# A change to a kernel

A Trainium2 kernel in raw Bass for eight cores. Each change is traced through the code before it is run; then its result is given, and at the end why.

## The inputs

From the reference program:

~~~python
kernel_name = 'mk_prb_d1_jaxref_2048_5848e3'
def setup_inputs(seed: int = 0):
    np.random.seed(seed)
    _w = jnp.asarray
    def _L0_attn_setup():
        import jax, jax.numpy as jnp
        import numpy as np
        HIDDEN = 2048
        NUM_HEADS = 16
        HEAD_DIM = HIDDEN // NUM_HEADS
        SCALE = HEAD_DIM ** (-0.5)
        key = jax.random.key(seed)
        ks = jax.random.split(key, 5)
        B, S = (2, 2048)
        init = HIDDEN ** (-0.5)
        return {'hidden_states': jax.random.normal(ks[0], (B, S, HIDDEN), dtype=jnp.float32), 'Wq': jax.random.normal(ks[1], (HIDDEN, HIDDEN), dtype=jnp.float32) * init, 'Wk': jax.random.normal(ks[2], (HIDDEN, HIDDEN), dtype=jnp.float32) * init, 'Wv': jax.random.normal(ks[3], (HIDDEN, HIDDEN), dtype=jnp.float32) * init, 'Wo': jax.random.normal(ks[4], (HIDDEN, HIDDEN), dtype=jnp.float32) * init}
    _L0_attn_in = _L0_attn_setup()
    def _L0_ffn_setup():
        import jax, jax.numpy as jnp
        import numpy as np
        B_, S, D = (4, 4096, 2048)
        OUT = 2048
        E, R = (8, 16)
        ALPHA = 32.0
        SCALING = ALPHA / R
        key = jax.random.key(seed)
        ks = jax.random.split(key, 6)
        x = jax.random.normal(ks[0], (B_, S, D), dtype=jnp.float32)
        W_base = jax.random.normal(ks[1], (OUT, D), dtype=jnp.float32) * D ** (-0.5)
        b_base = jax.random.normal(ks[2], (OUT,), dtype=jnp.float32) * 0.01
        router_W = jax.random.normal(ks[3], (E, D), dtype=jnp.float32) * D ** (-0.5)
        A = jax.random.normal(ks[4], (E, R, D), dtype=jnp.float32) * D ** (-0.5)
        Bw = jax.random.normal(ks[5], (E, OUT, R), dtype=jnp.float32) * 0.02
        return {'x': x, 'W_base': W_base, 'b_base': b_base, 'router_W': router_W, 'A': A, 'Bw': Bw}
    _L0_ffn_in = _L0_ffn_setup()
    _d = {
        "L0_attn_hidden_states": _L0_attn_in["hidden_states"],
        "L0_attn_Wq": _L0_attn_in["Wq"],
        "L0_attn_Wk": _L0_attn_in["Wk"],
        "L0_attn_Wv": _L0_attn_in["Wv"],
        "L0_attn_Wo": _L0_attn_in["Wo"],
        "L0_ffn_W_base": _L0_ffn_in["W_base"],
        "L0_ffn_b_base": _L0_ffn_in["b_base"],
        "L0_ffn_router_W": _L0_ffn_in["router_W"],
        "L0_ffn_A": _L0_ffn_in["A"],
        "L0_ffn_Bw": _L0_ffn_in["Bw"],
    }
    _x0 = _d["L0_attn_hidden_states"]
    _d["L0_attn_hidden_states"] = jax.random.normal(jax.random.fold_in(jax.random.key(seed), 1), (4, 2048, 2048), dtype=_x0.dtype)
    del _x0
    return _d
~~~

## The kernel

This version passes the check below. Parts that the changes do not touch are left out, as marked.

~~~python
import numpy as np
import ml_dtypes
import concourse.bass as bass
import concourse.mybir as mybir
from contextlib import ExitStack
from concourse.bass_utils import run_bass_kernel_spmd
F32 = mybir.dt.float32
BF16 = mybir.dt.bfloat16
AF = mybir.ActivationFunctionType
ALU = mybir.AluOpType
AX = mybir.AxisListType
D = 2048
S = 2048
SO = 1024
H = 16
E = 8
R = 16
NC_ = 16
TW = 256
NX = S // TW
XT = NC_ * TW
NT = S // 128
ER = E * R
AW = ER + E
WC = NC_ * 128
SCALE = 128.0 ** -0.5
SHIFT = -24.0
EPS = 1e-5
LAG = 3
NP = 5
PRO = (("V", 0), ("V", 1), ("V", 2), ("V", 3), ("K", 0), ("Q", 0), ("V", 4), ("V", 5), ("V", 6), ("V", 7), ("K", 1),
       ("Q", 1), ("V", 8), ("V", 9), ("V", 10), ("V", 11), ("K", 2), ("V", 12), ("V", 13), ("V", 14), ("K", 3),
       ("V", 15))
def pro_evicted(m):
    n = sum(kind == "V" for kind, _ in PRO[:m + 1])
    return n, m + 1 - n
def slot_units(h):
    if h < 15:
        units = [("K", s, 16) for s in range(4)] + [("Q", s, 16) for s in range(2)]
        if h < 12:
            units += [("V", 4 * (h % 4) + i, 16) for i in range(4)]
        return units
    return [("A", t, 4) for t in range(8)] + [("B", 0, 16), ("T", 0, 2), ("B", 1, 16)]
def ticks_after(h, t):
    total = sum(u[2] for u in slot_units(h))
    steps = 15 if 12 <= h < 15 else 16
    return min(total, -(-total * (t + 1) // steps))
def units_ending(h, t):
    out, at = [], 0
    before = ticks_after(h, t - 1) if t > 0 else 0
    for i, u in enumerate(slot_units(h)):
        at += u[2]
        if before < at <= ticks_after(h, t):
            out.append(i)
    return out
UNITS_BEFORE = [sum(10 if k < 12 else 6 for k in range(h)) for h in range(16)]
def turn(h, t):
    return 16 * h + t + max(h - 1, 0) + (1 if h >= 1 and t >= 2 else 0)
def sum_turn(h):
    return 16 * (h + 1) + 2 + h if h < 15 else turn(15, 15) + 1
def build():
    nc = bass.Bass("TRN2", target_bir_lowering=False)
    x_d = nc.dram_tensor("x", [NX, 128, NC_, TW], F32, kind="ExternalInput").ap()
    wq_d = nc.dram_tensor("wq", [H, 128, WC], F32, kind="ExternalInput").ap()
    wk_d = nc.dram_tensor("wk", [H, 128, WC], F32, kind="ExternalInput").ap()
    wv_d = nc.dram_tensor("wv", [4, 4, 128, WC], F32, kind="ExternalInput").ap()
    wo_d = nc.dram_tensor("wo", [NC_, 128, WC], F32, kind="ExternalInput").ap()
    wb_d = nc.dram_tensor("wb", [NC_, 128, WC], F32, kind="ExternalInput").ap()
    aw_d = nc.dram_tensor("aw", [128, NC_ * AW], F32, kind="ExternalInput").ap()
    bw_d = nc.dram_tensor("bw", [ER, D], F32, kind="ExternalInput").ap()
    bb_d = nc.dram_tensor("bb", [128, NC_], F32, kind="ExternalInput").ap()
    eye_d = nc.dram_tensor("eye", [128, 128], BF16, kind="ExternalInput").ap()
    y_d = nc.dram_tensor("y", [D, SO], F32, kind="ExternalOutput").ap()
    with ExitStack() as top:
        EC = top.enter_context
        def sb(name, shape, dt):
            return EC(nc.sbuf_tensor(name, shape, dt))
        xn_s = sb("xn_s", [128, NX * XT], BF16)
        attn_s = sb("attn_s", [128, H * SO], BF16)
        v_s = sb("v_s", [128, 2 * NT * 512], BF16)
        w_s = sb("w_s", [128, 8 * WC], BF16)
        k_s = sb("k_s", [128, 2 * S], BF16)
        q_s = sb("q_s", [128, 2 * SO], BF16)
        p_s = sb("p_s", [128, NP * SO], BF16)
        sum_s = sb("sum_s", [128, 2 * SO], BF16)
        rec_s = sb("rec_s", [128, SO], F32)
        aw_s = sb("aw_s", [128, NC_ * AW], BF16)
        bw_s = sb("bw_s", [ER, D], BF16)
        hm_s = sb("hm_s", [128, SO], BF16)
        ht_s = sb("ht_s", [128, SO], BF16)
        eye_s = sb("eye_s", [128, 128], BF16)
        mean_s = sb("mean_s", [128, 128], BF16)
        ones_s = sb("ones_s", [128, 128], BF16)
        comb_s = sb("comb_s", [128, 128], F32)
        r_s = sb("r_s", [128, NT], F32)
        warm_s = sb("warm_s", [128, 1], F32)
        bb_s = sb("bb_s", [128, NC_], F32)
        mx_s = sb("mx_s", [128, 8], F32)
        mk_s = sb("mk_s", [128, 8 * E], F32)
        c_s = sb("c_s", [128, 3], F32)
        sq_s = attn_s[:, 0:2 * XT]
        scr = attn_s[:, 2 * XT:2 * XT + 16 * TW]
        mp_s = scr[:, 0:2 * TW].bitcast(F32)
        sp_s = scr[:, 2 * TW:4 * TW].bitcast(F32)
        ln_s = scr[:, 4 * TW:6 * TW].bitcast(F32)
        mb_s = scr[:, 6 * TW:8 * TW]
        rb_s = scr[:, 8 * TW:16 * TW]
        stg_s = v_s[:, 0:NT * 512].bitcast(F32)
        P0 = EC(nc.psum_tensor("P0", [128, 1024], F32))
        P1 = EC(nc.psum_tensor("P1", [128, 1024], F32))
        PAV = EC(nc.psum_tensor("PAV", [128, 1024], F32))
        PPJ = EC(nc.psum_tensor("PPJ", [128, 1024], F32))
        PS = (P0, P1)
        def bank(b):
            return (P0, P1, PAV, PPJ)[b // 2][:, (b % 2) * 512:(b % 2 + 1) * 512]
        def sem(name):
            return EC(nc.semaphore(name))
        d_x = [sem(f"d_x{i}") for i in range(2 * NX)]
        d_wv = [sem(f"d_wv{i}") for i in range(4)]
        d_wk = [sem(f"d_wk{i}") for i in range(2)]
        d_wq = [sem(f"d_wq{i}") for i in range(2)]
        d_wo = [sem(f"d_wo{i}") for i in range(8)]
        d_xr = [sem(f"d_xr{i}") for i in range(4)]
        d_y = [sem(f"d_y{i}") for i in range(4)]
        d_aw, d_bw, d_bb, d_eye = (sem(n) for n in ("d_aw", "d_bw", "d_bb", "d_eye"))
        s_const, s_mp, s_mean, s_cen, s_sp, s_r, s_kq, s_xn, s_ev, s_rt, s_coll, s_norm, s_y = (
            sem(n) for n in ("s_const", "s_mp", "s_mean", "s_cen", "s_sp", "s_r", "s_kq", "s_xn", "s_ev", "s_rt",
                             "s_coll", "s_norm", "s_y"))
        a_warm, a_sq, a_ln, a_rstd, a_ev, a_turn, a_rec = (
            sem(n) for n in ("a_warm", "a_sq", "a_ln", "a_rstd", "a_ev", "a_turn", "a_rec"))
        t_m1, t_m2, t_s1, t_s2, t_r, t_pro, t_unit, t_sc, t_av, t_sum, t_base, t_y = (
            sem(n) for n in ("t_m1", "t_m2", "t_s1", "t_s2", "t_r", "t_pro", "t_unit", "t_sc", "t_av", "t_sum",
                             "t_base", "t_y"))
        xn4 = xn_s[:].rearrange("p (t c k) -> p t c k", c=NC_, k=TW)
        def xslice(c, s):
            return xn4[:, 2 * s:2 * s + 2, c, :]
        def xtok(c, t):
            o = (t // 2) * XT + c * TW + (t % 2) * 128
            return xn_s[:, o:o + 128]
        def two(ap):
            return ap.rearrange("p (a b) -> p a b", b=TW)
        def wslot(i):
            return w_s[:, i * WC:(i + 1) * WC]
        def wk(h, c):
            return wslot(4 + 2 * (h % 2))[:, c * 128:(c + 1) * 128]
        def wq(h, c):
            return wslot(5 + 2 * (h % 2))[:, c * 128:(c + 1) * 128]
        def wv(c):
            return w_s[:, c * 512:(c + 1) * 512]
        def kbuf(h):
            return k_s[:, (h % 2) * S:(h % 2 + 1) * S]
        def qbuf(h):
            return q_s[:, (h % 2) * SO:(h % 2 + 1) * SO]
        def vbuf(g, t):
            o = ((g % 2) * NT + t) * 512
            return v_s[:, o:o + 512]
        def pbuf(i):
            return p_s[:, (i % NP) * SO:(i % NP + 1) * SO]
        def sumbuf(h):
            return sum_s[:, (h % 2) * SO:(h % 2 + 1) * SO]
        def ybank(u):
            return bank(((7, 6), (0, 1), (2, 3), (4, 5))[u // 2 % 4][u % 2])
        def xres(u):
            return stg_s[:, (u % 4) * 512:(u % 4 + 1) * 512]
        def yout(u):
            return stg_s[:, (4 + u % 4) * 512:(5 + u % 4) * 512]
        block = EC(nc.Block())
        @block.sync
        def _(e):
            e.dma_start(out=eye_s[:], in_=eye_d).then_inc(d_eye, 16)
            e.dma_start(out=bb_s[:], in_=bb_d).then_inc(d_bb, 16)
            for u in range(32):
                j, s = u // 2, u % 2
                if u == 0:
                    e.wait_ge(t_av, 16 * 12)
                if u >= 4:
                    e.wait_ge(s_y, u - 3)
                e.dma_start(out=two(xres(u)), in_=x_d[2 * s:2 * s + 2, :, j, :].rearrange("t p k -> p t k")
                            ).then_inc(d_xr[u % 4], 16)
        @block.gpsimd
        def _(e):
            def load_x(i):
                for half in range(2):
                    o = i * XT + half * (XT // 2)
                    e.dma_start(out=xn_s[:, o:o + XT // 2].rearrange("p (c k) -> p c k", k=TW),
                                in_=x_d[i, :, half * 8:half * 8 + 8, :]).then_inc(d_x[2 * i + half], 16)
            def load_wv(g):
                for part in range(4):
                    e.dma_start(out=wslot(part), in_=wv_d[g, part]).then_inc(d_wv[part], 16)
            def load_wkq(h):
                e.dma_start(out=wslot(4 + 2 * (h % 2)), in_=wk_d[h]).then_inc(d_wk[h % 2], 16)
                e.dma_start(out=wslot(5 + 2 * (h % 2)), in_=wq_d[h]).then_inc(d_wq[h % 2], 16)
            def load_wo(n):
                src = (wb_d, wo_d)[n % 2][n // 2]
                e.dma_start(out=wslot(n % 8), in_=src).then_inc(d_wo[n % 8], 16)
            load_x(0)
            load_x(1)
            load_wv(0)
            load_wkq(0)
            for i in range(2, NX):
                load_x(i)
            load_wkq(1)
            e.dma_start(out=bw_s[:], in_=bw_d).then_inc(d_bw, 16)
            e.dma_start(out=aw_s[:], in_=aw_d).then_inc(d_aw, 16)
            e.wait_ge(t_pro, len(PRO))
            load_wv(1)
            for h in range(2, H):
                if h >= 3:
# ... lines 209 to 228 left out
        def _(e):
            e.memset(mean_s[:], 1.0 / D)
            e.memset(ones_s[:], 1.0)
            e.memset(comb_s[:], 1.0 / 32)
            e.memset(c_s[:, 0:1], SHIFT)
            e.memset(c_s[:, 1:2], EPS)
            e.memset(c_s[:, 2:3], 0.0).then_inc(s_const, 1)
            def xchunks(i, half):
                o = i * XT + half * (XT // 2)
                return xn_s[:, o:o + XT // 2].rearrange("p (c k) -> p c k", k=TW)
            def rows(buf, i):
                return buf[:, i * TW:(i + 1) * TW].unsqueeze(1).to_broadcast([128, NC_ // 2, TW])
            def mean_parts(i):
                e.wait_ge(t_m1, i + 1)
                if i >= 1:
                    e.wait_ge(t_m2, i)
                e.tensor_copy(mp_s, bank(0)[:, 0:TW]).then_inc(s_mp, 1)
            def centre(i):
                e.wait_ge(t_m2, i + 1)
                if i >= 2:
                    e.wait_ge(s_cen, 2 * i - 2)
                e.tensor_copy(mb_s[:, (i % 2) * TW:(i % 2 + 1) * TW], bank(1)[:, 0:TW]).then_inc(s_mean, 1)
                e.wait_ge(s_mean, i + 1)
                for half in range(2):
                    e.tensor_sub(xchunks(i, half), xchunks(i, half), rows(mb_s, i % 2)).then_inc(s_cen, 1)
            def square_parts(i):
                e.wait_ge(t_s1, i + 1)
                if i >= 1:
                    e.wait_ge(t_s2, i)
                e.tensor_copy(sp_s, bank(2)[:, 0:TW]).then_inc(s_sp, 1)
            def by_token(i):
                e.wait_ge(t_r, i + 1)
                e.tensor_copy(r_s[:, 2 * i:2 * i + 2], bank(3)[:, TW:TW + 2]).then_inc(s_r, 1)
            def evict_kq(kind, s):
                m = PRO.index((kind, s))
                e.wait_ge(t_pro, m + 1)
                e.wait_ge(a_rstd, 2 * s + 2)
                dst = kbuf(0) if kind == "K" else qbuf(0)
                e.tensor_mul(dst[:, s * 512:(s + 1) * 512], bank(4 + m % 4), rb_s[:, s * 512:(s + 1) * 512]
                             ).then_inc(s_kq, 1)
            def scale(i):
                e.wait_ge(t_pro, (6, 6, 12, 12, 17, 17, 22, 22)[i])
                e.wait_ge(a_rstd, i + 1)
                e.wait_ge(a_sq, 2 * i + 2)
                e.wait_ge(s_cen, 2 * i + 2)
                for half in range(2):
                    e.tensor_mul(xchunks(i, half), xchunks(i, half), rows(rb_s, i)).then_inc(s_xn, 1)
            mean_parts(0)
            centre(0)
            mean_parts(1)
            centre(1)
            square_parts(0)
            square_parts(1)
            by_token(0)
            by_token(1)
            mean_parts(2)
            evict_kq("K", 0)
            centre(2)
            evict_kq("Q", 0)
            mean_parts(3)
            square_parts(2)
            centre(3)
            scale(0)
            by_token(2)
            mean_parts(4)
            scale(1)
            square_parts(3)
            centre(4)
            mean_parts(5)
            by_token(3)
            evict_kq("K", 1)
            centre(5)
            square_parts(4)
            mean_parts(6)
            evict_kq("Q", 1)
            centre(6)
            scale(2)
            by_token(4)
            scale(3)
            square_parts(5)
            mean_parts(7)
            centre(7)
            by_token(5)
            square_parts(6)
            square_parts(7)
            evict_kq("K", 2)
            by_token(6)
            scale(4)
            scale(5)
            by_token(7)
            evict_kq("K", 3)
            scale(6)
            scale(7)
            def collapse(g):
                h, t = g // 16, g % 16
                e.wait_ge(a_turn, turn(h, t) + 1)
                if t == 0:
                    if h >= 2:
                        e.wait_ge(t_sum, h - 1)
                    e.tensor_copy(sumbuf(h), pbuf(g)).then_inc(s_coll, 1)
                else:
                    e.wait_ge(s_coll, g)
                    e.tensor_add(sumbuf(h), sumbuf(h), pbuf(g)).then_inc(s_coll, 1)
            def normalise(h):
                e.wait_ge(a_rec, h + 1)
                e.wait_ge(t_av, 16 * (h + 1))
                e.tensor_mul(attn_s[:, h * SO:(h + 1) * SO], PAV[:], rec_s[:]).then_inc(s_norm, 1)
            def evict(h, i):
                kind, idx, _ = slot_units(h)[i]
# ... lines 338 to 375 left out
            for u in range(31):
# ... lines 377 to 381 left out
                e.scalar_tensor_tensor(yout(u), ybank(u), bb_s[:, j:j + 1], xres(u),
                                       ALU.add, ALU.add).then_inc(s_y, 1)
            for half in range(2):
                part = slice(half * TW, (half + 1) * TW)
                e.wait_ge(t_y, 32 + half)
                if half == 0:
                    e.wait_ge(d_xr[3], 16 * 8)
                    e.wait_ge(d_y[3], 16 * 7)
                e.scalar_tensor_tensor(yout(31)[:, part], ybank(31 + half)[:, 0:TW], bb_s[:, 15:16],
                                       xres(31)[:, part], ALU.add, ALU.add).then_inc(s_y, 1)
        @block.scalar
        def _(e):
            e.wait_ge(s_const, 1)
            e.activation(warm_s[:], c_s[:, 2:3], AF.Exp, bias=c_s[:, 2:3]).then_inc(a_warm, 1)
            def square(i):
                for half in range(2):
                    e.wait_ge(s_cen, 2 * i + half + 1)
                    if i >= 2:
                        e.wait_ge(t_s1, i - 1)
                    o, q = i * XT + half * (XT // 2), (i % 2) * XT + half * (XT // 2)
                    e.activation(sq_s[:, q:q + XT // 2], xn_s[:, o:o + XT // 2], AF.Square,
                                 bias=c_s[:, 2:3]).then_inc(a_sq, 1)
            def rstd(i):
                e.wait_ge(t_s2, i + 1)
                if i >= 1:
                    e.wait_ge(a_rstd, i)
                e.activation(ln_s, bank(3)[:, 0:TW], AF.Ln, bias=c_s[:, 1:2]).then_inc(a_ln, 1)
                e.wait_ge(a_ln, i + 1)
                e.activation(rb_s[:, i * TW:(i + 1) * TW], ln_s, AF.Exp, bias=c_s[:, 2:3],
                             scale=-0.5).then_inc(a_rstd, 1)
            def evict_v(*tiles):
                for t in tiles:
                    m = PRO.index(("V", t))
                    e.wait_ge(t_pro, m + 1)
                    e.wait_ge(s_r, t // 2 + 1)
                    e.activation(vbuf(0, t), bank(4 + m % 4), AF.Copy, scale=r_s[:, t:t + 1]).then_inc(a_ev, 1)
            square(0)
            square(1)
            rstd(0)
            rstd(1)
            evict_v(0, 1, 2, 3)
            square(2)
            rstd(2)
            square(3)
            evict_v(4, 5)
            rstd(3)
            square(4)
            evict_v(6, 7)
            rstd(4)
            square(5)
            evict_v(8)
            square(6)
            rstd(5)
            evict_v(9, 10)
            square(7)
            rstd(6)
            evict_v(11)
            rstd(7)
            evict_v(12, 13, 14, 15)
            def recip(h):
                e.wait_ge(t_sum, h + 1)
                if h >= 1:
                    e.wait_ge(s_norm, h)
                e.activation(rec_s[:], PS[sum_turn(h) % 2][:], AF.Ln, bias=c_s[:, 2:3]).then_inc(a_turn, 1)
                e.wait_ge(a_turn, sum_turn(h) + 1)
                e.activation(rec_s[:], rec_s[:], AF.Exp, bias=c_s[:, 2:3], scale=-1.0).then_inc(a_rec, 1)
            for h in range(H):
                for t in range(16):
                    g = 16 * h + t
                    e.wait_ge(t_sc, g + 1)
                    if g >= NP:
                        e.wait_ge(t_av, g - NP + 1)
                        e.wait_ge(s_coll, g - NP + 1)
                    e.activation(pbuf(g), PS[turn(h, t) % 2][:], AF.Exp, bias=c_s[:, 0:1],
                                 scale=SCALE).then_inc(a_turn, 1)
                    if h >= 1 and t == 1:
                        recip(h - 1)
            recip(15)
            for u in range(31):
                j, s = u // 2, u % 2
                e.wait_ge(s_y, u + 1)
                e.dma_start(out=y_d[j * 128:(j + 1) * 128, s * 512:(s + 1) * 512], in_=yout(u)
                            ).then_inc(d_y[u % 4], 16)
            for half in range(2):
                o = SO - 2 * TW + half * TW
                e.wait_ge(s_y, 32 + half)
                e.dma_start(out=y_d[15 * 128:16 * 128, o:o + TW], in_=yout(31)[:, half * TW:(half + 1) * TW]
                            ).then_inc(d_y[3], 16)
            for i in range(4):
                e.wait_ge(d_y[i], 16 * (9 if i == 3 else 8))
        @block.tensor
        def _(e):
            e.wait_ge(s_const, 1)
            def quarter(out, c):
                return out[32 * (c % 4):32 * (c % 4) + 32, 0:TW]
            def mean_parts(i):
                if i >= 1:
                    e.wait_ge(s_mp, i)
                for c in range(NC_):
                    if c % 8 == 0:
                        e.wait_ge(d_x[2 * i + c // 8], 16)
                    last = e.matmul(quarter(bank(0), c), lhsT=mean_s[:, 0:32], rhs=xn4[:, i, c, :],
                                    start=(c < 4), stop=(c >= NC_ - 4), tile_position=(0, 32 * (c % 4)))
                last.then_inc(t_m1, 1)
            def mean(i):
                e.wait_ge(s_mp, i + 1)
                if i >= 1:
                    e.wait_ge(s_mean, i)
                e.matmul(bank(1)[:, 0:TW], lhsT=comb_s[:], rhs=mp_s, start=True, stop=True).then_inc(t_m2, 1)
            def square_parts(i):
                if i >= 1:
                    e.wait_ge(s_sp, i)
                for c in range(NC_):
                    if c % 8 == 0:
                        e.wait_ge(a_sq, 2 * i + c // 8 + 1)
                    o = (i % 2) * XT + c * TW
                    last = e.matmul(quarter(bank(2), c), lhsT=mean_s[:, 0:32], rhs=sq_s[:, o:o + TW],
                                    start=(c < 4), stop=(c >= NC_ - 4), tile_position=(0, 32 * (c % 4)))
                last.then_inc(t_s1, 1)
            def variance(i):
                e.wait_ge(s_sp, i + 1)
                if i >= 1:
                    e.wait_ge(a_ln, i)
                    e.wait_ge(s_r, i)
                e.matmul(bank(3)[:, 0:TW], lhsT=comb_s[:], rhs=sp_s, start=True, stop=True).then_inc(t_s2, 1)
            def by_token(i):
                e.wait_ge(a_rstd, i + 1)
                for k in range(2):
                    o = i * TW + k * 128
                    last = e.matmul(bank(3)[:, TW + k:TW + k + 1], lhsT=rb_s[0:1, o:o + 128], rhs=ones_s[0:1, 0:1],
                                    start=True, stop=True)
                last.then_inc(t_r, 1)
            def pro_bank(m):
                if m >= 4:
                    v, kq = pro_evicted(m - 4)
                    if PRO[m - 4][0] == "V":
                        e.wait_ge(a_ev, v)
                    else:
                        e.wait_ge(s_kq, kq)
                return bank(4 + m % 4)
            def pro_v(t):
                out = pro_bank(PRO.index(("V", t)))
                for c in range(NC_):
                    if c % 8 == 0:
                        e.wait_ge(s_cen, 2 * (t // 2) + c // 8 + 1)
                    last = e.matmul(out, lhsT=xtok(c, t), rhs=wv(c), start=(c == 0), stop=(c == NC_ - 1))
                    if c == NC_ - 1:
                        last.then_inc(t_pro, 1)
                    if c == 7:
                        yield
            def pro_kq(kind, s):
                out = pro_bank(PRO.index((kind, s)))
                e.wait_ge(s_cen, 4 * s + 4)
                w = wk if kind == "K" else wq
                for c in range(NC_):
                    last = e.matmul(two(out), lhsT=w(0, c), rhs=xslice(c, s), start=(c == 0), stop=(c == NC_ - 1))
                    if c == NC_ - 1:
                        last.then_inc(t_pro, 1)
                    if c == 7:
                        yield
            def both(unit):
                for _ in unit:
                    pass
# ... lines 545 to 571 left out
            e.wait_ge(d_wq[0], 16)
            unit = pro_kq("Q", 0)
            next(unit)
            mean(2)
            both(unit)
            unit = pro_v(4)
            next(unit)
            mean_parts(3)
            both(unit)
            square_parts(2)
            mean(3)
            unit = pro_v(5)
            next(unit)
            variance(2)
            both(unit)
            unit = pro_v(6)
            next(unit)
            by_token(2)
            mean_parts(4)
            both(unit)
            unit = pro_v(7)
            next(unit)
            square_parts(3)
            mean(4)
            both(unit)
            variance(3)
            mean_parts(5)
            both(pro_kq("K", 1))
            by_token(3)
            mean(5)
            unit = pro_kq("Q", 1)
            next(unit)
            square_parts(4)
            mean_parts(6)
            both(unit)
            variance(4)
            mean(6)
            both(pro_v(8))
            by_token(4)
            unit = pro_v(9)
            next(unit)
            square_parts(5)
            mean_parts(7)
            both(unit)
            variance(5)
            mean(7)
            both(pro_v(10))
            by_token(5)
            square_parts(6)
            unit = pro_v(11)
            next(unit)
            variance(6)
            both(unit)
            unit = pro_kq("K", 2)
            next(unit)
            square_parts(7)
            both(unit)
            unit = pro_v(12)
            next(unit)
            by_token(6)
            both(unit)
            variance(7)
            both(pro_v(13))
            by_token(7)
            both(pro_v(14))
            both(pro_kq("K", 3))
            both(pro_v(15))
            def base(j, s, out):
                n = 2 * j
                e.wait_ge(d_wo[n % 8], 16 * (n // 8 + 1))
                for c in range(NC_):
                    last = e.matmul(two(out), lhsT=wslot(n % 8)[:, c * 128:(c + 1) * 128], rhs=xslice(c, s),
                                    start=(c == 0), stop=False)
                    if c == NC_ - 1 and s == 1:
                        last.then_inc(t_base, 1)
                    yield
            def fill(h):
                for i, (kind, idx, _) in enumerate(slot_units(h)):
                    n = UNITS_BEFORE[h] + (8 if kind == "T" else i)
                    if kind == "B":
                        e.wait_ge(s_ev, UNITS_BEFORE[15] + 8 + idx)
                        yield from base(0, idx, ybank(idx))
                        continue
                    out = bank(6 + n % 2)
                    if n < 2:
                        e.wait_ge(a_ev, pro_evicted(len(PRO) - 4 + n)[0])
                    else:
                        e.wait_ge(s_ev, n - 1)
# ... lines 660 to 698 left out
                    if kind == "T":
                        e.wait_ge(d_eye, 16)
                        e.wait_ge(s_ev, UNITS_BEFORE[15] + 8)
                        for t in range(8):
                            last = e.transpose(out.bitcast(BF16)[:, t * 128:(t + 1) * 128],
                                               hm_s[:, t * 128:(t + 1) * 128], eye_s[:])
                            if t == 7:
                                last.then_inc(t_unit, 1)
                            if t % 4 == 3:
                                yield
            def scores(h, t):
                if t == 0:
                    if h == 0:
                        e.wait_ge(s_kq, 6)
                        e.wait_ge(s_mean, NX)
                    else:
                        e.wait_ge(s_ev, UNITS_BEFORE[h - 1] + 6)
                if turn(h, t) == 1:
                    e.wait_ge(s_r, NX)
                if turn(h, t) >= 2:
                    e.wait_ge(a_turn, turn(h, t) - 1)
                for s in range(2):
                    last = e.matmul(PS[turn(h, t) % 2][:, s * 512:(s + 1) * 512],
                                    lhsT=kbuf(h)[:, t * 128:(t + 1) * 128], rhs=qbuf(h)[:, s * 512:(s + 1) * 512],
                                    start=True, stop=True)
                last.then_inc(t_sc, 1)
            def weighted(g):
                h, t = g // 16, g % 16
                e.wait_ge(a_turn, turn(h, t) + 1)
                if t == 0:
                    if h == 0:
                        e.wait_ge(a_ev, NT)
                    else:
                        e.wait_ge(s_norm, h)
                        if h % 4 == 0:
# ... lines 734 to 739 left out
            def row_sums(h):
                e.wait_ge(s_coll, 16 * (h + 1))
                e.wait_ge(a_turn, sum_turn(h) - 1)
                for s in range(2):
                    last = e.matmul(PS[sum_turn(h) % 2][:, s * 512:(s + 1) * 512], lhsT=ones_s[:],
                                    rhs=sumbuf(h)[:, s * 512:(s + 1) * 512], start=True, stop=True)
                last.then_inc(t_sum, 1)
# ... lines 747 to 791 left out
            for half in range(2):
                e.wait_ge(s_y, 24 + half)
                out = ybank(31 + half)[:, 0:TW]
                o = SO - 2 * TW + half * TW
# ... lines 796 to 804 left out
def _heads(w):
    w = np.asarray(w, np.float32).reshape(NC_, 128, NC_, 128)
    return np.ascontiguousarray(w.transpose(0, 3, 2, 1)).reshape(NC_, 128, WC)
def kernel(L0_attn_hidden_states, L0_attn_Wq, L0_attn_Wk, L0_attn_Wv,
# ... lines 809 to 811 left out
    B = x.shape[0]
    wv = np.asarray(L0_attn_Wv, np.float32).reshape(4, 512, 4, 4, 128)
    aw = np.concatenate([np.asarray(L0_ffn_A, np.float32).reshape(ER, D),
                         np.asarray(L0_ffn_router_W, np.float32)], axis=0)
    shared = {
        "wq": _heads(L0_attn_Wq),
        "wk": _heads(L0_attn_Wk),
        "wv": np.ascontiguousarray(wv.transpose(0, 2, 4, 3, 1)).reshape(4, 4, 128, WC),
        "wo": _heads(L0_attn_Wo),
        "wb": _heads(L0_ffn_W_base),
        "aw": np.ascontiguousarray(aw.reshape(AW, NC_, 128).transpose(2, 1, 0)).reshape(128, NC_ * AW),
        "bw": np.ascontiguousarray(np.asarray(L0_ffn_Bw, np.float32).transpose(0, 2, 1).reshape(ER, D)),
        "bb": np.ascontiguousarray(np.asarray(L0_ffn_b_base, np.float32).reshape(NC_, 128).T),
        "eye": np.eye(128, dtype=ml_dtypes.bfloat16),
    }
    in_maps = []
    for core in range(2 * B):
        b, g = divmod(core, 2)
        seq = np.roll(x[b], -g * SO, axis=0)
        m = dict(shared)
        m["x"] = np.ascontiguousarray(seq.reshape(NX, TW, NC_, 128).transpose(0, 3, 2, 1))
        in_maps.append(m)
    nc = build()
    res = run_bass_kernel_spmd(nc, in_maps, core_ids=list(range(2 * B)))
    out = np.empty((B, S, D), dtype=np.float32)
    for core in range(2 * B):
        b, g = divmod(core, 2)
# ... lines 839 to 841 left out
~~~

## The check

Each version is built for the chip and then run in the instruction-level simulator with its race detector on. The run must end, and the outputs must be finite and agree with the reference within bounds. A version can fail by a data race, a semaphore race, a deadlock, NaN or inf, wrong values, a read of memory that it has not written, or a refusal by the build. The simulator fills memory that was never written with NaN and refuses most reads of bytes that still belong to an earlier tile.

## Change 1, to the kernel above

~~~diff
--- before.py
+++ after.py
@@ -28,6 +28,8 @@
 EPS = 1e-5
 LAG = 3
 NP = 5
+BY_ROW = (4, 5, 6)
+BY_SUM = (0, 1, 2, 3, 7)
 PRO = (("V", 0), ("V", 1), ("V", 2), ("V", 3), ("K", 0), ("Q", 0), ("V", 4), ("V", 5), ("V", 6), ("V", 7), ("K", 1),
        ("Q", 1), ("V", 8), ("V", 9), ("V", 10), ("V", 11), ("K", 2), ("V", 12), ("V", 13), ("V", 14), ("K", 3),
        ("V", 15))
@@ -70,6 +72,7 @@
     bw_d = nc.dram_tensor("bw", [ER, D], F32, kind="ExternalInput").ap()
     bb_d = nc.dram_tensor("bb", [128, NC_], F32, kind="ExternalInput").ap()
     eye_d = nc.dram_tensor("eye", [128, 128], BF16, kind="ExternalInput").ap()
+    xt_d = nc.dram_tensor("xt", [len(BY_ROW), 128, 2, D], F32, kind="ExternalInput").ap()
     y_d = nc.dram_tensor("y", [D, SO], F32, kind="ExternalOutput").ap()
     with ExitStack() as top:
         EC = top.enter_context
@@ -94,6 +97,11 @@
         comb_s = sb("comb_s", [128, 128], F32)
         r_s = sb("r_s", [128, NT], F32)
         warm_s = sb("warm_s", [128, 1], F32)
+        bn_s = sb("bn_s", [128, 2 * 4 * 6], F32)
+        mv_s = sb("mv_s", [128, 2 * 2 * len(BY_ROW)], F32)
+        lt_s = sb("lt_s", [128, 2], F32)
+        dm_s = sb("dm_s", [128, TW], BF16)
+        dr_s = sb("dr_s", [128, TW], BF16)
         bb_s = sb("bb_s", [128, NC_], F32)
         mx_s = sb("mx_s", [128, 8], F32)
         mk_s = sb("mk_s", [128, 8 * E], F32)
@@ -105,6 +113,7 @@
         ln_s = scr[:, 4 * TW:6 * TW].bitcast(F32)
         mb_s = scr[:, 6 * TW:8 * TW]
         rb_s = scr[:, 8 * TW:16 * TW]
+        xt_s = (attn_s[:, 12 * 1024:16 * 1024], attn_s[:, 0:XT])
         stg_s = v_s[:, 0:NT * 512].bitcast(F32)
         P0 = EC(nc.psum_tensor("P0", [128, 1024], F32))
         P1 = EC(nc.psum_tensor("P1", [128, 1024], F32))
@@ -116,6 +125,7 @@
         def sem(name):
             return EC(nc.semaphore(name))
         d_x = [sem(f"d_x{i}") for i in range(2 * NX)]
+        d_xt = [sem(f"d_xt{i}") for i in range(len(BY_ROW))]
         d_wv = [sem(f"d_wv{i}") for i in range(4)]
         d_wk = [sem(f"d_wk{i}") for i in range(2)]
         d_wq = [sem(f"d_wq{i}") for i in range(2)]
@@ -123,6 +133,7 @@
         d_xr = [sem(f"d_xr{i}") for i in range(4)]
         d_y = [sem(f"d_y{i}") for i in range(4)]
         d_aw, d_bw, d_bb, d_eye = (sem(n) for n in ("d_aw", "d_bw", "d_bb", "d_eye"))
+        s_bn, s_mv, s_dm, s_dr, a_lt, a_rt = (sem(n) for n in ("s_bn", "s_mv", "s_dm", "s_dr", "a_lt", "a_rt"))
         s_const, s_mp, s_mean, s_cen, s_sp, s_r, s_kq, s_xn, s_ev, s_rt, s_coll, s_norm, s_y = (
             sem(n) for n in ("s_const", "s_mp", "s_mean", "s_cen", "s_sp", "s_r", "s_kq", "s_xn", "s_ev", "s_rt",
                              "s_coll", "s_norm", "s_y"))
@@ -197,8 +208,16 @@
             load_x(1)
             load_wv(0)
             load_wkq(0)
-            for i in range(2, NX):
+            load_x(2)
+            load_x(3)
+            for k, i in enumerate(BY_ROW):
+                if k == 1:
+                    e.wait_ge(t_s1, 3)
+                if k == 2:
+                    e.wait_ge(s_mv, 2)
+                e.dma_start(out=xt_s[k % 2].rearrange("p (t w) -> p t w", w=D), in_=xt_d[k]).then_inc(d_xt[k], 16)
                 load_x(i)
+            load_x(7)
             load_wkq(1)
             e.dma_start(out=bw_s[:], in_=bw_d).then_inc(d_bw, 16)
             e.dma_start(out=aw_s[:], in_=aw_d).then_inc(d_aw, 16)
@@ -239,7 +258,7 @@
             def rows(buf, i):
                 return buf[:, i * TW:(i + 1) * TW].unsqueeze(1).to_broadcast([128, NC_ // 2, TW])
             def mean_parts(i):
-                e.wait_ge(t_m1, i + 1)
+                e.wait_ge(t_m1, BY_SUM.index(i) + 1)
                 if i >= 1:
                     e.wait_ge(t_m2, i)
                 e.tensor_copy(mp_s, bank(0)[:, 0:TW]).then_inc(s_mp, 1)
@@ -250,15 +269,43 @@
                 e.tensor_copy(mb_s[:, (i % 2) * TW:(i % 2 + 1) * TW], bank(1)[:, 0:TW]).then_inc(s_mean, 1)
                 e.wait_ge(s_mean, i + 1)
                 for half in range(2):
+                    if i in BY_ROW:
+                        e.wait_ge(d_x[2 * i + half], 16)
                     e.tensor_sub(xchunks(i, half), xchunks(i, half), rows(mb_s, i % 2)).then_inc(s_cen, 1)
             def square_parts(i):
-                e.wait_ge(t_s1, i + 1)
+                e.wait_ge(t_s1, BY_SUM.index(i) + 1)
                 if i >= 1:
                     e.wait_ge(t_s2, i)
                 e.tensor_copy(sp_s, bank(2)[:, 0:TW]).then_inc(s_sp, 1)
             def by_token(i):
-                e.wait_ge(t_r, i + 1)
+                e.wait_ge(t_r, BY_SUM.index(i) + 1)
                 e.tensor_copy(r_s[:, 2 * i:2 * i + 2], bank(3)[:, TW:TW + 2]).then_inc(s_r, 1)
+            def row_moments(i, k):
+                n = BY_ROW.index(i)
+                if k == 0:
+                    e.wait_ge(d_xt[n], 16)
+                if n >= 1:
+                    e.wait_ge(s_mv, 2 * n)
+                for j in range(4):
+                    e.bn_stats(out=bn_s[:, (4 * k + j) * 6:(4 * k + j + 1) * 6],
+                               in_=xt_s[n % 2][:, k * D + j * 512:k * D + (j + 1) * 512]).then_inc(s_bn, 1)
+                e.wait_ge(s_bn, 8 * n + 4 * k + 4)
+                o = 2 * (2 * n + k)
+                e.bn_aggr(out=mv_s[:, o:o + 2], in_=bn_s[:, 24 * k:24 * k + 24]).then_inc(s_mv, 1)
+            def diagonals(i):
+                n = BY_ROW.index(i)
+                e.wait_ge(d_eye, 16)
+                e.wait_ge(s_mv, 2 * n + 2)
+                if n >= 1:
+                    e.wait_ge(t_s2, i)
+                for k in range(2):
+                    o = 2 * (2 * n + k)
+                    e.tensor_scalar(dm_s[:, k * 128:(k + 1) * 128], eye_s[:], mv_s[:, o:o + 1], 1.0,
+                                    ALU.mult, ALU.mult).then_inc(s_dm, 1)
+                e.wait_ge(a_rt, n + 1)
+                for k in range(2):
+                    e.tensor_scalar(dr_s[:, k * 128:(k + 1) * 128], eye_s[:], r_s[:, 2 * i + k:2 * i + k + 1], 1.0,
+                                    ALU.mult, ALU.mult).then_inc(s_dr, 1)
             def evict_kq(kind, s):
                 m = PRO.index((kind, s))
                 e.wait_ge(t_pro, m + 1)
@@ -269,7 +316,8 @@
             def scale(i):
                 e.wait_ge(t_pro, (6, 6, 12, 12, 17, 17, 22, 22)[i])
                 e.wait_ge(a_rstd, i + 1)
-                e.wait_ge(a_sq, 2 * i + 2)
+                if i in BY_SUM:
+                    e.wait_ge(a_sq, 2 * BY_SUM.index(i) + 2)
                 e.wait_ge(s_cen, 2 * i + 2)
                 for half in range(2):
                     e.tensor_mul(xchunks(i, half), xchunks(i, half), rows(rb_s, i)).then_inc(s_xn, 1)
@@ -288,35 +336,35 @@
             mean_parts(3)
             square_parts(2)
             centre(3)
-            scale(0)
+            row_moments(4, 0)
             by_token(2)
-            mean_parts(4)
-            scale(1)
+            row_moments(4, 1)
             square_parts(3)
+            diagonals(4)
             centre(4)
-            mean_parts(5)
             by_token(3)
             evict_kq("K", 1)
+            row_moments(5, 0)
+            evict_kq("Q", 1)
+            row_moments(5, 1)
+            diagonals(5)
             centre(5)
-            square_parts(4)
-            mean_parts(6)
-            evict_kq("Q", 1)
+            scale(0)
+            row_moments(6, 0)
+            row_moments(6, 1)
+            diagonals(6)
             centre(6)
-            scale(2)
-            by_token(4)
-            scale(3)
-            square_parts(5)
+            evict_kq("K", 2)
+            scale(1)
             mean_parts(7)
             centre(7)
-            by_token(5)
-            square_parts(6)
+            scale(2)
+            scale(3)
             square_parts(7)
-            evict_kq("K", 2)
-            by_token(6)
             scale(4)
-            scale(5)
             by_token(7)
             evict_kq("K", 3)
+            scale(5)
             scale(6)
             scale(7)
             def collapse(g):
@@ -397,7 +445,7 @@
                 for half in range(2):
                     e.wait_ge(s_cen, 2 * i + half + 1)
                     if i >= 2:
-                        e.wait_ge(t_s1, i - 1)
+                        e.wait_ge(t_s1, 4 if i == 7 else i - 1)
                     o, q = i * XT + half * (XT // 2), (i % 2) * XT + half * (XT // 2)
                     e.activation(sq_s[:, q:q + XT // 2], xn_s[:, o:o + XT // 2], AF.Square,
                                  bias=c_s[:, 2:3]).then_inc(a_sq, 1)
@@ -406,14 +454,29 @@
                 if i >= 1:
                     e.wait_ge(a_rstd, i)
                 e.activation(ln_s, bank(3)[:, 0:TW], AF.Ln, bias=c_s[:, 1:2]).then_inc(a_ln, 1)
-                e.wait_ge(a_ln, i + 1)
+                e.wait_ge(a_ln, BY_SUM.index(i) + 1)
                 e.activation(rb_s[:, i * TW:(i + 1) * TW], ln_s, AF.Exp, bias=c_s[:, 2:3],
                              scale=-0.5).then_inc(a_rstd, 1)
+            def row_rstd(i):
+                n = BY_ROW.index(i)
+                e.wait_ge(s_mv, 2 * n + 2)
+                if n >= 1:
+                    e.wait_ge(a_rt, n)
+                e.activation(lt_s[:], mv_s[:, 4 * n:4 * n + 4].rearrange("p (k v) -> p k v", v=2)[:, :, 1], AF.Ln,
+                             bias=c_s[:, 1:2]).then_inc(a_lt, 1)
+                e.wait_ge(a_lt, n + 1)
+                e.activation(r_s[:, 2 * i:2 * i + 2], lt_s[:], AF.Exp, bias=c_s[:, 2:3], scale=-0.5).then_inc(a_rt, 1)
+            def spread_rstd(i):
+                e.wait_ge(t_s2, i + 1)
+                e.activation(rb_s[:, i * TW:(i + 1) * TW], bank(2)[:, 0:TW], AF.Copy).then_inc(a_rstd, 1)
             def evict_v(*tiles):
                 for t in tiles:
                     m = PRO.index(("V", t))
                     e.wait_ge(t_pro, m + 1)
-                    e.wait_ge(s_r, t // 2 + 1)
+                    if t // 2 in BY_SUM:
+                        e.wait_ge(s_r, BY_SUM.index(t // 2) + 1)
+                    else:
+                        e.wait_ge(a_rt, BY_ROW.index(t // 2) + 1)
                     e.activation(vbuf(0, t), bank(4 + m % 4), AF.Copy, scale=r_s[:, t:t + 1]).then_inc(a_ev, 1)
             square(0)
             square(1)
@@ -424,20 +487,22 @@
             rstd(2)
             square(3)
             evict_v(4, 5)
+            row_rstd(4)
             rstd(3)
-            square(4)
+            spread_rstd(4)
             evict_v(6, 7)
-            rstd(4)
-            square(5)
+            row_rstd(5)
             evict_v(8)
-            square(6)
-            rstd(5)
+            spread_rstd(5)
             evict_v(9, 10)
+            row_rstd(6)
+            evict_v(11)
+            spread_rstd(6)
+            evict_v(12)
             square(7)
-            rstd(6)
-            evict_v(11)
+            evict_v(13)
             rstd(7)
-            evict_v(12, 13, 14, 15)
+            evict_v(14, 15)
             def recip(h):
                 e.wait_ge(t_sum, h + 1)
                 if h >= 1:
@@ -476,7 +541,7 @@
                 return out[32 * (c % 4):32 * (c % 4) + 32, 0:TW]
             def mean_parts(i):
                 if i >= 1:
-                    e.wait_ge(s_mp, i)
+                    e.wait_ge(s_mp, BY_SUM.index(i))
                 for c in range(NC_):
                     if c % 8 == 0:
                         e.wait_ge(d_x[2 * i + c // 8], 16)
@@ -484,25 +549,28 @@
                                     start=(c < 4), stop=(c >= NC_ - 4), tile_position=(0, 32 * (c % 4)))
                 last.then_inc(t_m1, 1)
             def mean(i):
-                e.wait_ge(s_mp, i + 1)
+                e.wait_ge(s_mp, BY_SUM.index(i) + 1)
                 if i >= 1:
                     e.wait_ge(s_mean, i)
                 e.matmul(bank(1)[:, 0:TW], lhsT=comb_s[:], rhs=mp_s, start=True, stop=True).then_inc(t_m2, 1)
             def square_parts(i):
+                n = BY_SUM.index(i)
                 if i >= 1:
-                    e.wait_ge(s_sp, i)
+                    e.wait_ge(s_sp, n)
+                if i == 7:
+                    e.wait_ge(a_rstd, 7)
                 for c in range(NC_):
                     if c % 8 == 0:
-                        e.wait_ge(a_sq, 2 * i + c // 8 + 1)
+                        e.wait_ge(a_sq, 2 * n + c // 8 + 1)
                     o = (i % 2) * XT + c * TW
                     last = e.matmul(quarter(bank(2), c), lhsT=mean_s[:, 0:32], rhs=sq_s[:, o:o + TW],
                                     start=(c < 4), stop=(c >= NC_ - 4), tile_position=(0, 32 * (c % 4)))
                 last.then_inc(t_s1, 1)
             def variance(i):
-                e.wait_ge(s_sp, i + 1)
+                e.wait_ge(s_sp, BY_SUM.index(i) + 1)
                 if i >= 1:
-                    e.wait_ge(a_ln, i)
-                    e.wait_ge(s_r, i)
+                    e.wait_ge(a_ln, BY_SUM.index(i))
+                    e.wait_ge(s_r, BY_SUM.index(i))
                 e.matmul(bank(3)[:, 0:TW], lhsT=comb_s[:], rhs=sp_s, start=True, stop=True).then_inc(t_s2, 1)
             def by_token(i):
                 e.wait_ge(a_rstd, i + 1)
@@ -511,6 +579,15 @@
                     last = e.matmul(bank(3)[:, TW + k:TW + k + 1], lhsT=rb_s[0:1, o:o + 128], rhs=ones_s[0:1, 0:1],
                                     start=True, stop=True)
                 last.then_inc(t_r, 1)
+            def spread(i):
+                n = BY_ROW.index(i)
+                e.wait_ge(s_mean, i)
+                e.wait_ge(s_dm, 2 * n + 2)
+                e.matmul(bank(1)[:, 0:TW], lhsT=ones_s[:], rhs=dm_s[:], start=True, stop=True).then_inc(t_m2, 1)
+                e.wait_ge(s_sp, 4)
+                e.wait_ge(a_rstd, i)
+                e.wait_ge(s_dr, 2 * n + 2)
+                e.matmul(bank(2)[:, 0:TW], lhsT=ones_s[:], rhs=dr_s[:], start=True, stop=True).then_inc(t_s2, 1)
             def pro_bank(m):
                 if m >= 4:
                     v, kq = pro_evicted(m - 4)
@@ -587,55 +664,45 @@
             unit = pro_v(6)
             next(unit)
             by_token(2)
-            mean_parts(4)
             both(unit)
             unit = pro_v(7)
             next(unit)
             square_parts(3)
-            mean(4)
             both(unit)
             variance(3)
-            mean_parts(5)
-            both(pro_kq("K", 1))
+            unit = pro_kq("K", 1)
+            next(unit)
+            spread(4)
+            both(unit)
             by_token(3)
-            mean(5)
-            unit = pro_kq("Q", 1)
-            next(unit)
-            square_parts(4)
-            mean_parts(6)
-            both(unit)
-            variance(4)
-            mean(6)
+            both(pro_kq("Q", 1))
             both(pro_v(8))
-            by_token(4)
             unit = pro_v(9)
             next(unit)
-            square_parts(5)
+            spread(5)
+            both(unit)
+            both(pro_v(10))
+            both(pro_v(11))
+            unit = pro_kq("K", 2)
+            next(unit)
+            spread(6)
+            both(unit)
+            both(pro_v(12))
             mean_parts(7)
-            both(unit)
-            variance(5)
+            unit = pro_v(13)
+            next(unit)
             mean(7)
-            both(pro_v(10))
-            by_token(5)
-            square_parts(6)
-            unit = pro_v(11)
-            next(unit)
-            variance(6)
-            both(unit)
-            unit = pro_kq("K", 2)
+            both(unit)
+            both(pro_v(14))
+            unit = pro_kq("K", 3)
             next(unit)
             square_parts(7)
             both(unit)
-            unit = pro_v(12)
-            next(unit)
-            by_token(6)
-            both(unit)
             variance(7)
-            both(pro_v(13))
+            unit = pro_v(15)
+            next(unit)
             by_token(7)
-            both(pro_v(14))
-            both(pro_kq("K", 3))
-            both(pro_v(15))
+            both(unit)
             def base(j, s, out):
                 n = 2 * j
                 e.wait_ge(d_wo[n % 8], 16 * (n // 8 + 1))
@@ -714,7 +781,7 @@
                     else:
                         e.wait_ge(s_ev, UNITS_BEFORE[h - 1] + 6)
                 if turn(h, t) == 1:
-                    e.wait_ge(s_r, NX)
+                    e.wait_ge(s_r, len(BY_SUM))
                 if turn(h, t) >= 2:
                     e.wait_ge(a_turn, turn(h, t) - 1)
                 for s in range(2):
@@ -829,6 +896,8 @@
         b, g = divmod(core, 2)
         seq = np.roll(x[b], -g * SO, axis=0)
         m = dict(shared)
+        m["xt"] = np.ascontiguousarray(np.stack([seq[i * TW:(i + 1) * TW].reshape(2, 128, D).transpose(1, 0, 2)
+                                                 for i in BY_ROW]))
         m["x"] = np.ascontiguousarray(seq.reshape(NX, TW, NC_, 128).transpose(0, 3, 2, 1))
         in_maps.append(m)
     nc = build()
~~~

### Trace

1. Hunks in order.
 - Constants `BY_ROW` and `BY_SUM`, and DRAM input `xt` [3,128,2,2048].
 - New SBUF tensors `bn_s`, `mv_s`, `lt_s`, `dm_s`, `dr_s`. `xt_s` is a pair of views into `attn_s`.
 - Semaphores `d_xt` (3), `s_bn`, `s_mv`, `s_dm`, `s_dr`, `a_lt`, `a_rt`.
 - gpsimd: x loads interleaved with xt loads, with waits on `t_s1` and `s_mv`.
 - Vector: counts through `BY_SUM.index`, new `row_moments` and `diagonals`, `scale` and the schedule changed.
 - Scalar: `square`, `rstd`, `row_rstd`, `spread_rstd`, `evict_v`, schedule.
 - Tensor: renumbered waits, `spread` into banks 1 and 2, schedule, the `s_r` wait in `scores`.
 - Host: `xt` array.

2. Space. Old per-partition bytes: xn 65536, attn, v and w 98304, k 8192, q 4096, p 10240, sum 4096, rec 4096, aw 4352, bw 4096, hm and ht 4096, eye, mean and ones 768, comb 512, small ones 432. The sum is 208816. New: 192+48+8+512+512 = 1272, giving 210088. The Trainium skill's SBUF page puts the usable size near 208 KiB, 212992 bytes. About 2900 bytes remain, more than rounding 28 tensors up to 32 bytes can take. Semaphores total about 85; of the 256 on the core, some are reserved.

3. Overlap of `xt_s`. `xt_s[0]` is elements 12288..16383. `sq_s` is 0..8191 and `scr` 8192..12287, so it is free in the prologue. `xt_s[1]` is 0..4095, the even square slot, used by squares 0 and 2. Could the DMA overwrite unread squares? `e.wait_ge(t_s1, 3)` follows the PE reads of squares 0, 1, 2; square 3 and square 7 use the odd slot. Closed. The third load reuses `xt_s[0]` after `s_mv` 2; the `bn_aggr` giving it waited on `s_bn` 8, so all eight reads are finished. `normalise` later writes these bytes from Vector, which had already waited on `d_xt`.

4. Data layout. Host `reshape(2,128,D).transpose(1,0,2)` puts token k*128+p at partition p, row k. `dm_s` column k*128+p holds eye times the mean, so ones.T @ dm gives every partition that token's mean, in the column order of `xn4`. `bn_aggr` yields mean and variance at `o`, `o+1`; `[:, :, 1]` picks the two variances, matching `r_s` columns 2i, 2i+1. The mean and rstd are bf16-rounded, as `mb_s` and `rb_s` already were. `bn_stats` takes 512 elements and writes 6 floats; four make the 24 that `bn_aggr` reads.

5. Reuse of small buffers. `bn_s` is rewritten for n=1 after `s_mv` 2 and for n=2 after 4. `dm_s` and `dr_s` for tile 5 wait `t_s2` 5, the second matmul of `spread(4)`; matmuls complete in order, so both were read. `lt_s` waits `a_rt` n. `eye_s` is awaited with `d_eye`. The ACT-written `r_s` is read by Vector after `a_rt` n+1 and by `evict_v` after the same count. Tile 6 gives `s_bn` 24, `s_mv` 6, `a_rt` 3, all reached.

6. PSUM banks.
 - Bank 1: `spread(i)` waits `s_mean` i, so Vector's copy for tile i-1 is over.
 - Bank 2: `spread(4)` waits `s_sp` 4 and `a_rstd` 4; `spread(5)` waits `a_rstd` 5, that is `spread_rstd(4)` done. Does `square_parts(7)` start over ACT's read for tile 6? It adds `e.wait_ge(a_rstd, 7)`, and ACT's order rstd 0-3, spread 4-6 makes 7 the right count.
 - Bank 3: `variance(7)` waits `a_ln` 4 and `s_r` 4; `by_token(7)` waits `a_rstd` 8.
 - `scores`: turn 0 waits `s_mean` 8, still reached by eight `centre` calls. Turn 1 waits `s_r` 5, reached by tiles 0,1,2,3,7; bank 2's last reader gave `s_sp` 5, which `variance(7)` awaited.

7. Counts for tile 7: index 4. `t_m1` 5, `s_mp` 5, `t_s1` 5, `a_sq` 9 and 10, `t_r` 5, `a_ln` 5 each have exactly five (or ten) producers. `t_m2`, `t_s2`, `a_rstd`, `s_mean` and `s_cen` keep one per tile (two for `s_cen`), in tile order on one engine each. `square(7)` waits `t_s1` 4, covering square 3 in its slot.

8. Removed waits. Row tiles no longer get their x load ordered through `mean_parts`; `centre` adds `d_x[2*i+half]` before each subtraction. The `a_sq` wait in `scale` goes for tiles 4-6, whose x no square reads. `scale` thresholds still cover the V, K, Q readers: tile 4 waits `t_pro` 17, with V8, V9 and K2 at most position 16.

9. Deadlock, tile 4. PE in K1 needs `a_ev` 5 and `s_cen` 8, then `spread(4)` needs `s_dm` 2, `s_dr` 2, `a_rstd` 4. Vector reaches `diagonals(4)` after `square_parts(3)`, whose `t_s1` 4 was signalled in V7. Vector's `by_token(2)` precedes, with PE's matching one in V6, and frees ACT's evict of V4. ACT then runs `row_rstd(4)` on `s_mv` 2 and `rstd(3)` on `t_s2` 4, from `variance(3)` before K1. No cycle.

10. Tile 5. V8 needs `a_ev` 7 and `s_cen` 10; V6's evict needs `s_r` 4, from Vector's `by_token(3)` after `centre(4)`, and PE issued its own just after K1. Vector next evicts K1 (`t_pro` 11), takes the first moments, then Q1 (`t_pro` 12), both finished ahead of V8. xt 5 was loaded after `t_s1` 3. `row_rstd(5)` follows evicts 6, 7. `spread(5)` within V9 then proceeds.

11. Tile 6 and the end. V10 needs `s_kq` 3 and `s_cen` 12; K2 needs `a_ev` 9. `diagonals(6)` needs `t_s2` 6 and `a_rt` 3; ACT's `row_rstd(6)` waits on evicts 9, 10, whose `t_pro` 14, 15 precede K2. Vector's K2 evict comes after `centre(6)`, which `spread(6)` frees mid-K2. `mean_parts(7)` on PE precedes V13, and Vector copies after `scale(1)` (`t_pro` 6). V14 needs `s_cen` 16, from `centre(7)` on `mean(7)`. K3 needs `s_kq` 5; `square(7)` follows evict 12 at `t_pro` 18. `rstd(7)` follows evict 13 and `variance(7)`, so V15's `by_token(7)` can run; evicts 14, 15 wait `s_r` 5, which Vector gives after `scale(4)` (`t_pro` 17). All close.

12. Operand legality. `tensor_scalar` takes a bf16 SBUF tensor, an fp32 [128,1] pointer and an immediate, all starting at partition 0. ACT reads PSUM bank 2 as fp32 and writes SBUF. The xt DMA casts on gpsimd, where casting is allowed. The Trainium skill does not say how `bn_stats` and `bn_aggr` take their operands; the shapes used are consistent.

13. Left out: gpsimd's later loads, PE's first units, parts of `fill`, `weighted` and `kernel`. Early tiles 0-3 have index equal to i, so their counts are unchanged. No printed line yields a fault. The riskiest access is the xt load into the even square slot, closed by `e.wait_ge(t_s1, 3)`; next is bank 2's reuse, closed by `a_rstd` 7. The forecast is a pass.

Verdict before the run: it passes the check (chance of passing: 86 in 100).

### Result

The version passed the check. It also gave the right result on a Trainium2 chip.

## Why change 1 passed

A near version failed with a data race:

~~~text
PsumBankConflict: PSUM bank conflict (core 0): Activation READ(P1) and the earlier PE WRITE(P1) both use PSUM bank 3, partitions 0-31, and nothing orders them: the earlier instruction is PE instruction #322 and engine Activation is only synchronized with PE instructions through #312.
Prior Instruction I-3556 :  PE Matmult out=[dt.float32@P1_set+769:[[1024, 128], [1, 1]]] in=[dt.bfloat16@ones_s_set:[[128, 1], [1, 1]], dt.bfloat16@attn_s_set+11136:[[16384, 1], [1, 128]]] start_tensor_calc=True stop_tensor_calc=True tile_size=(32, 128) tile_position=(0, 0)  update:S[t_r]++1
[cut]
~~~

From that version to this one:

~~~diff
--- before.py
+++ after.py
@@ -270,4 +270,6 @@
                 e.wait_ge(s_mean, i + 1)
                 for half in range(2):
+                    if i in BY_ROW:
+                        e.wait_ge(d_x[2 * i + half], 16)
                     e.tensor_sub(xchunks(i, half), xchunks(i, half), rows(mb_s, i % 2)).then_inc(s_cen, 1)
             def square_parts(i):
@@ -467,5 +469,5 @@
             def spread_rstd(i):
                 e.wait_ge(t_s2, i + 1)
-                e.activation(rb_s[:, i * TW:(i + 1) * TW], bank(3)[:, 0:TW], AF.Copy).then_inc(a_rstd, 1)
+                e.activation(rb_s[:, i * TW:(i + 1) * TW], bank(2)[:, 0:TW], AF.Copy).then_inc(a_rstd, 1)
             def evict_v(*tiles):
                 for t in tiles:
@@ -556,4 +558,6 @@
                 if i >= 1:
                     e.wait_ge(s_sp, n)
+                if i == 7:
+                    e.wait_ge(a_rstd, 7)
                 for c in range(NC_):
                     if c % 8 == 0:
@@ -565,9 +569,7 @@
             def variance(i):
                 e.wait_ge(s_sp, BY_SUM.index(i) + 1)
-                if 1 <= i < 4:
-                    e.wait_ge(a_ln, i)
-                    e.wait_ge(s_r, i)
-                if i == 7:
-                    e.wait_ge(a_rstd, 7)
+                if i >= 1:
+                    e.wait_ge(a_ln, BY_SUM.index(i))
+                    e.wait_ge(s_r, BY_SUM.index(i))
                 e.matmul(bank(3)[:, 0:TW], lhsT=comb_s[:], rhs=sp_s, start=True, stop=True).then_inc(t_s2, 1)
             def by_token(i):
@@ -583,11 +585,8 @@
                 e.wait_ge(s_dm, 2 * n + 2)
                 e.matmul(bank(1)[:, 0:TW], lhsT=ones_s[:], rhs=dm_s[:], start=True, stop=True).then_inc(t_m2, 1)
-                if n == 0:
-                    e.wait_ge(a_ln, 4)
-                    e.wait_ge(s_r, 3)
-                else:
-                    e.wait_ge(a_rstd, i)
+                e.wait_ge(s_sp, 4)
+                e.wait_ge(a_rstd, i)
                 e.wait_ge(s_dr, 2 * n + 2)
-                e.matmul(bank(3)[:, 0:TW], lhsT=ones_s[:], rhs=dr_s[:], start=True, stop=True).then_inc(t_s2, 1)
+                e.matmul(bank(2)[:, 0:TW], lhsT=ones_s[:], rhs=dr_s[:], start=True, stop=True).then_inc(t_s2, 1)
             def pro_bank(m):
                 if m >= 4:
~~~

The easiest place to break is PSUM bank 3, which `by_token(i)` shares with `variance(i)`. In the prologue of the passing version ACT reads bank 3 only in `rstd(i)`. `by_token(i)` writes columns 256 and 257 after `e.wait_ge(a_rstd, i + 1)`, so that read has ended. The row tiles' reciprocal deviations go to bank 2: `e.matmul(bank(2)[:, 0:TW], lhsT=ones_s[:], rhs=dr_s[:], ...)`, read by `spread_rstd`.

The near version put both in bank 3. The message's PE write at `P1_set+769` is bank 3, column 257, and `attn_s_set+11136` is `rb_s` offset 896, so it is `by_token(3)`, k=1. The ACT read is cut off, but the counts point to `spread_rstd(4)`, which waits for `t_s2` 5 from `spread(4)`. PE issues `spread(4)`, eight matmuls of K1, then the two of `by_token(3)`: 312 + 8 + 2 = 322 fits the message. `by_token(3)` waits only for `a_rstd` 4, given by `rstd(3)`, so nothing orders the two.

The deciding rule, from the message and the Trainium skill's PSUM page, goes by bank and partitions: different columns do not help. On bank 2, `e.wait_ge(a_rstd, 7)` in `square_parts(7)` holds PE until ACT's read for tile 6 has ended. The wait there for `a_sq` 9 points the same way, since ACT gives that count in `square(7)`, which it issues after `spread_rstd(6)`. A version without the `a_rstd` wait was not run. The repair also adds `e.wait_ge(d_x[2 * i + half], 16)` in `centre`. Without it no printed line orders a row tile's x load before the subtraction, but that is a separate gap which the message does not report.

The trace in hindsight. The forecast was right. Step 6 decided it: it orders bank 2's users by `s_sp` 4, `a_rstd` 4 and 5, and then `a_rstd` 7. It stops short on bank 3, where it checks tile 7 only and never sets `by_token(3)`, which PE issues after `spread(4)`, against ACT's reads; that is where the near version failed. The pass settles step 12's open point on `bn_stats` and `bn_aggr` operands for this use. Step 13 left the later gpsimd loads and PE's first units unread, so the pass, not the trace, covers them.

To carry over. When a change adds a matmul and a read by another engine to a PSUM bank, list every later write to that bank on the PE queue, disjoint columns included, and find the semaphore that makes each wait for the new read.
